# A change to a kernel

A Trainium2 kernel in raw Bass. Each change is traced through the code before it is run; then its result is given, and at the end why.

## The inputs

From the reference program:

~~~python
kernel_name = 'mk_adaln_d2_jaxref_r8_ca90e5'
~~~

The reference program's inputs, by name, type and shape:

~~~text
L0_attn_hidden_states: float32 [8, 256, 128]
L0_attn_Wq: float32 [128, 128]
L0_attn_bq: float32 [128]
L0_attn_Wv: float32 [128, 128]
L0_attn_bv: float32 [128]
L0_attn_anomaly_matrix: float32 [128, 128]
L0_ffn_router_w: float32 [128, 8]
L0_ffn_router_b: float32 [8]
L0_ffn_sw1: float32 [128, 256]
L0_ffn_sb1: float32 [256]
L0_ffn_sw2: float32 [256, 128]
L0_ffn_sb2: float32 [128]
L0_ffn_rw1: float32 [8, 128, 256]
L0_ffn_rb1: float32 [8, 256]
L0_ffn_rw2: float32 [8, 256, 128]
L0_ffn_rb2: float32 [8, 128]
L0_c: float32 [8, 128]
L0_wmod: float32 [128, 768]
L1_attn_Wq: float32 [128, 128]
L1_attn_bq: float32 [128]
L1_attn_Wk: float32 [128, 128]
L1_attn_bk: float32 [128]
L1_attn_Wv: float32 [128, 128]
L1_attn_bv: float32 [128]
L1_attn_temperature: float32 [16, 1, 1]
L1_ffn_gate_w: float32 [8, 128]
L1_ffn_w_gate: float32 [8, 128, 176]
L1_ffn_w_up: float32 [8, 128, 176]
L1_ffn_w_down: float32 [8, 176, 128]
L1_ffn_sw_gate: float32 [128, 176]
L1_ffn_sw_up: float32 [128, 176]
L1_ffn_sw_down: float32 [176, 128]
L1_ffn_shared_gate_w: float32 [1, 128]
L1_c: float32 [8, 128]
L1_wmod: float32 [128, 768]
~~~

## The kernel

This version passes the check below. Parts that the changes do not touch are left out, as marked.

~~~python
from contextlib import ExitStack
import concourse.bass as bass
from concourse import mybir
D = 128
B, S = 8, 256
TOK = B * S
NT = TOK // D
TPB = S // D
NP = B // 2
TPP = NT // NP
PT = TOK // NP
E = 8
H0 = 256
C0 = H0 // D
H1 = 176
F1 = (E + 1) * H1
C1 = -(-F1 // D)
FP = C1 * D
# ... lines 19 to 27 left out
WAVES = 2
QPW = NP // WAVES
TPW = NT // WAVES
# ... lines 31 to 34 left out
def two_block_adaln(nc, a, out, scratch):
# ... lines 36 to 38 left out
    with ExitStack() as ctx:
# ... lines 40 to 44 left out
        SC = sb("SC", [128, NT, D])
        AO = SC
        XT = sb("XT", [128, TOK])
# ... lines 48 to 64 left out
        ident = sb("ident", [128, 128])
        ones = sb("ones", [128, 128])
# ... lines 67 to 89 left out
        stage1 = tmp[:, :, :].rearrange("p r n -> p (r n)")[:, 0:FP]
# ... lines 91 to 98 left out
        with ExitStack() as ffn0:
# ... lines 100 to 104 left out
            tri = sb_ffn0("tri", [128, D])
            tab = sb_ffn0("tab", [128, NTAB])
            M = sb_ffn0("M", [128, WAVES, TPW + 1, E])
# ... lines 108 to 146 left out
        P = ctx.enter_context(nc.psum_tensor("P", [128, 8, PT], fp32))
        names = ["ld_c", "ld_i", "ld_mod0", "ld_mod1", "ld_b", "ld_w0", "ld_v0", "ld_up0", "ld_down0", "ld_w1", "silu_done",
                 "mod_ps", "mod_sb", "mod_done", "gates_ready", "gate_ps", "gate_sb", "rows_ready", "rows_out", "wt_clear",
# ... lines 150 to 153 left out
                 "zeroed", "stage_loaded", "w1_high", "w1_low",
# ... lines 155 to 157 left out
                 "q1_ps", "q1_sb", "kv_ps",
                 "kvs_ready", "s1_ps", "nm1_ready", "e1_ready", "rz_ready", "qs_ready", "c1_ps",
# ... lines 160 to 166 stand in the diff
        ld_x = [sem(f"ld_x{p}") for p in range(NP)]
        kv_out = [sem(f"kv_out{r}") for r in range(KVR)]
# ... lines 169 to 201 left out
        def _(sp):
# ... lines 203 to 244 left out
            sp.dma_start(scratch["gr"].rearrange("l b d -> b l d"), gr[:, :].rearrange("b (l d) -> b l d", l=3)
                         ).then_inc(s["rows_out"], 16)
            sp.wait_ge(s["rows_out"], 16)
# ... lines 248 to 259 left out
            def load_experts_1(w):
                sp.wait_ge(s["zeroed"], w + 1)
                if w < 2:
                    routed, shared = (("L1_ffn_w_gate", "L1_ffn_sw_gate"), ("L1_ffn_w_up", "L1_ffn_sw_up"))[w]
                    sp.dma_start(stage1[:, 0:E * H1].rearrange("p (e i) -> p e i", e=E),
                                 a[routed].rearrange("e d i -> d e i")).then_inc(s["stage_loaded"], 16)
                    sp.dma_start(stage1[:, E * H1:F1], a[shared]).then_inc(s["stage_loaded"], 16)
                else:
                    n = E * H1 // D
                    down = stage1.rearrange("p (c d) -> p c d", d=D)
                    sp.dma_start(down[:, 0:n, :],
                                 a["L1_ffn_w_down"].rearrange("e i d -> (e i) d").rearrange("(c p) d -> p c d", p=128)
                                 ).then_inc(s["stage_loaded"], 16)
                    sp.dma_start(down[:, n, :], a["L1_ffn_sw_down"][0:D, :]).then_inc(s["stage_loaded"], 16)
                    sp.dma_start(down[0:H1 - D, n + 1, :], a["L1_ffn_sw_down"][D:H1, :]
                                 ).then_inc(s["stage_loaded"], 16)
            def gates_store(p):
                sp.wait_ge(s["wt_sb"], NP + p + 1)
# ... lines 278 to 289 left out
            def tile_load(n):
                w, i = tile(n)
                if i == 0:
                    sp.wait_ge(scattered[w], 16 * 2 * TPW)
# ... lines 294 to 296 left out
            def tile_store(n):
                w, i = tile(n)
                sp.wait_ge(s["ty_sb"], n + 1)
# ... lines 300 to 317 left out
            def attention_out(b):
                sp.wait_ge(s["o1_ready"], GPB * (b + 1))
                for j in range(HPG):
                    dst = scratch["ao"][b * S:(b + 1) * S, :].rearrange(
                        "(g j d h) c -> j d g (h c)", j=HPG, d=DH, h=2)[j]
                    sp.dma_start(dst, O[32 * j:32 * j + DH, b % 2, :, :]).then_inc(ao_out[b % 2], 16)
                sp.wait_ge(ao_out[b % 2], 16 * HPG * (b // 2 + 1))
                if b >= 2:
                    sp.wait_ge(ao_in[b % 2], 16 * (b // 2))
                sp.dma_start(AO[:, TPB * b:TPB * b + TPB, :],
                             scratch["ao"][b * S:(b + 1) * S, :].rearrange("(t p) c -> p t c", p=128)
                             ).then_inc(ao_in[b % 2], 16)
# ... lines 330 to 335 left out
            for n in range(XGR, WAVES * TILES + 7):
# ... lines 337 to 340 left out
                if n - 4 == TILES + KV_AT + 1:
                    kv_store(0, 0)
# ... lines 343 to 361 stand in the diff
            for n in range(GR):
                gate_load(n)
            attention_out(B - 2)
            attention_out(B - 1)
            for n in range(GR, NP * C1):
# ... lines 367 to 374 left out
            store_rows(NP - 1)
            sp.wait_ge(stored, 16 * NP)
        @block.gpsimd
        def _(pool):
            nc.gpsimd.memset(ones[:, :], 1.0).then_inc(s["pool_const"], 1)
# ... lines 380 to 384 left out
            nc.gpsimd.memset(M[:, :, :, :], 0.0).then_inc(s["wt_clear"], 1)
            pool.wait_ge(s["pool_const"], 4)
            def root(k, p):
                pool.wait_ge(s[f"ve_ready{k}"], p + 1)
                ts = slice(TPP * p, TPP * p + TPP)
                nc.gpsimd.tensor_tensor(rstd[:, k, ts], ve[:, k, ts], mhalf[:, 0:TPP], ALU.pow
                                        ).then_inc(s[f"rstd_ready{k}"], 1)
# ... lines 392 to 401 left out
            def low_input(p):
                pool.wait_ge(s["xh_ready"], p + 1)
                nc.gpsimd.tensor_tensor(XL[:, p % 2, :], XT[:, cols(p)], XH[:, p % 2, :].bitcast(fp32), ALU.subtract
                                        ).then_inc(s["xl_ready"], 1)
            def scatter(w):
                pool.wait_ge(s["dest_ready"], w + 1)
# ... lines 408 to 423 stand in the diff
            def combine(p):
                pool.wait_ge(gathered[p % 2], 16 * 2 * TPP * (p // 2 + 1))
                pool.wait_ge(s["sy_read"], p + 1)
                pool.wait_ge(mrow_in[2], 16)
                ts = slice(TPP * p, TPP * p + TPP)
                for k in range(2):
# ... lines 430 to 443 stand in the diff
            root(0, 0)
            root(0, 1)
            norm(0)
            root(0, 2)
            norm(1)
            root(0, 3)
# ... lines 450 to 453 left out
            root(1, 0)
            for b in range(2, 4):
                add_attention0(b)
            root(1, 1)
            for b in range(4, 6):
                add_attention0(b)
            root(1, 2)
# ... lines 461 to 494 stand in the diff
                pool.wait_ge(s["w1_high"], 4 * w + q + 1)
                nc.gpsimd.tensor_tensor(WL[:, d], stage1[:, c], WH[:, d].bitcast(fp32), ALU.subtract
                                        ).then_inc(s["w1_low"], 1)
# ... lines 498 to 509 left out
            def attention_residual(b):
                ts = slice(TPB * b, TPB * b + TPB)
                pool.wait_ge(ao_in[b % 2], 16 * (b // 2 + 1))
                nc.gpsimd.tensor_tensor(AO[:, ts, :], AO[:, ts, :],
                                        mrow1[:, b, :].unsqueeze(1).broadcast_to([128, TPB, D]), ALU.mult
# ... lines 515 to 534 stand in the diff
                if g == 8:
                    clear(1)
                if g == 18:
                    clear(2)
                for w, quarters in enumerate(((4, 5, 6, 7), (11, 13, 15, 17), (23, 25, 26, 27))):
                    if g in quarters:
                        split(w, quarters.index(g))
# ... lines 542 to 547 left out
            for n in range(NP * C1):
# ... lines 549 to 557 left out
        def _(dve):
# ... lines 559 to 572 left out
            def ln_stats(k, p, half=None):
# ... lines 574 to 581 stand in the diff
                    last = v.bn_stats(st[:, t, :], X[:, t, :])
# ... lines 583 to 590 left out
            def ln_apply(k, p, half=None):
                dve.wait_ge(s[f"rstd_ready{k}"], p + 1)
                if k >= 1:
                    dve.wait_ge(s[f"xt_ps{k - 1}"], p + 1)
                if k == 2:
                    dve.wait_ge(scattered[p // QPW], 16 * 2 * TPW)
                for t in {None: tiles(p), 0: tiles(p)[0:2], 1: tiles(p)[2:4]}[half]:
                    last = v.tensor_scalar(SC[:, t, :], X[:, t, :], mv[:, k, t, 0:1],
                                           rstd[:, k, t:t + 1], ALU.subtract, ALU.mult)
                if half != 0:
                    last.then_inc(s[f"xn_ready{k}"], 1)
            def router_logits(l, p):
                n, n9, ts = NP * l + p, E + l, half(p)
                dve.wait_ge(s["r_ps"], n + 1)
                R = P[:, MISC, 0:TPP * n9].rearrange("p (t e) -> p t e", e=n9)
                if l == 0:
                    link(v.tensor_tensor(lg[:, ts, 0:E], R, rb0[:, :].unsqueeze(1).broadcast_to([128, TPP, E]), ALU.add))
                else:
                    link(v.tensor_copy(lg[:, ts, :], R))
                link(v.reduce_max(nmr[:, ts], lg[:, ts, 0:E], AX.X))
                if l == 1:
                    v.tensor_scalar(ld[:, ts, E], lg[:, ts, E], -1.0, None, ALU.mult)
                v.tensor_tensor(ld[:, ts, 0:E], lg[:, ts, 0:E],
                                nmr[:, ts].unsqueeze(2).broadcast_to([128, TPP, E]), ALU.subtract
                                ).then_inc(s["rd_ready"], 1)
            def router_weights(l, p, part):
# ... lines 617 to 663 left out
            def destinations(w):
# ... lines 665 to 672 stand in the diff
                link(v.tensor_tensor(upto[:, :, :], nt[:, :].unsqueeze(1).broadcast_to([128, E, E]),
# ... lines 674 to 676 left out
                link(v.scalar_tensor_tensor(out=place[:, :, :], in0=tbase[:, :].unsqueeze(1).broadcast_to([128, TPW, E]),
                                            scalar=float(D), in1=ranks, op0=ALU.mult, op1=ALU.add))
                link(v.tensor_tensor(spot[:, :, :, :], oh[:, :, :, :],
                                     place[:, :, :].unsqueeze(2).broadcast_to([128, TPW, 2, E]), ALU.mult))
# ... lines 681 to 686 left out
                v.tensor_scalar(wcol[:, w, 0:TILES], which[:, :], float(H0), None, ALU.mult
                                ).then_inc(s["wcol_ready"], 1)
            def shared_experts(p):
                dve.wait_ge(s["sy_ps"], p + 1)
                dve.wait_ge(mrow_in[2], 16)
                link(v.tensor_tensor(ysh[:, :].rearrange("p (b t d) -> p b t d", t=TPB, d=D),
                                     P[:, SIDE, :].rearrange("p (b t d) -> p b t d", t=TPB, d=D),
                                     mrow5[:, 2 * p:2 * p + 2, :].unsqueeze(2).broadcast_to([128, 2, TPB, D]), ALU.mult))
                v.tensor_tensor(X[:, pair(p), :], X[:, pair(p), :], ysh[:, :].rearrange("p (t d) -> p t d", d=D), ALU.add
                                ).then_inc(s["sy_read"], 1)
            def combine(p):
# ... lines 698 to 710 left out
                link(v.tensor_tensor(y, y, mrow5[:, 2 * p:2 * p + 2, :].unsqueeze(2).broadcast_to([128, 2, TPB, D]),
# ... lines 712 to 719 stand in the diff
                    dve.wait_ge(s["hg_ready"], n - 1)
                v.tensor_tensor(hb[:, n % 2, :], P[:, bank_h(n), 0:H0], B1[:, bass.ds(at, H0)], ALU.add
                                ).then_inc(s["hb_ready"], 1)
            def tile_out(n):
                dve.wait_ge(s["ty_ps"], n + 1)
                if n >= XGR:
                    dve.wait_ge(yg_out[n % XGR], 16 * (n // XGR))
                v.tensor_copy(yg[:, n % XGR, :], P[:, BANK_TY, 0:D]).then_inc(s["ty_sb"], 1)
# ... lines 728 to 734 stand in the diff
                    dve.wait_ge(s["z_ps"], p - 1)
# ... lines 736 to 741 left out
            def add_experts(p):
                dve.wait_ge(s["z_ps"], p + 1)
                v.tensor_tensor(X[:, pair(p), :], X[:, pair(p), :],
                                P[:, MISC, :].rearrange("p (t d) -> p t d", d=D), ALU.add
# ... lines 746 to 801 left out
            def maxima0(b):
                dve.wait_ge(s["s0_ps"], b + 1)
                ts = slice(TPB * b, TPB * b + TPB)
                v.tensor_reduce(nm0[:, ts], P[:, bank_s0(b), :].rearrange("p (i t) -> p i t", i=TPB),
                                AX.X, ALU.max, negate=True).then_inc(s["nm0_ready"], 1)
            def context0(b):
# ... lines 808 to 848 left out
            maxima0(2)
            unit_input(2)
            context0(0)
            squares_sum(3)
            maxima0(3)
            norms(3)
            context0(1)
            maxima0(4)
            unit_input(3)
            ln_stats(1, 0)
            values(2)
            context0(2)
# ... lines 861 to 895 stand in the diff
                w, i = tile(n)
                if n >= 3:
                    tile_out(n - 3)
# ... lines 899 to 920 stand in the diff
                        for k in range(2):
# ... lines 922 to 940 left out
            def outputs(g):
# ... lines 942 to 944 left out
                    dve.wait_ge(ao_out[b % 2], 16 * HPG * (b // 2))
# ... lines 946 to 952 stand in the diff
                if g + 1 < NG:
# ... lines 954 to 965 stand in the diff
                    if i == 15:
                        ln_stats(3, p)
                    if i == 16:
                        ln_apply(3, p)
                    if i == 21:
                        router_logits(1, p)
                    if 22 <= i < 25:
                        router_weights(1, p, i - 22)
# ... lines 974 to 977 left out
            router_weights(1, 1, 2)
# ... lines 979 to 1010 left out
        def _(act):
            sc = nc.scalar
            act.wait_ge(s["ld_c"], 16 * N_LD["ld_c"])
            sc.activation(scT[:, :, :], cT[:, :, :], ACT.Silu).then_inc(s["silu_done"], 1)
# ... lines 1015 to 1024 left out
            def squares(p):
                act.wait_ge(s["hh_ready"], 2 * p + 1)
                sc.activation(HH[:, cols(p)], XT[:, cols(p)], ACT.Square).then_inc(s["hh_ready"], 1)
            def queries0(p):
                act.wait_ge(s["q0_ps"], p + 1)
                sc.activation(qT[:, cols(p)], P[:, bank_q0[p], :], ACT.Identity, bias=b0q[:, :]).then_inc(s["q0_sb"], 1)
            def anomaly_queries(p):
                act.wait_ge(s["tq_ps"], p + 1)
                sc.activation(tqT[:, cols(p)], P[:, bank_tq[p], :], ACT.Copy, scale=D ** -0.5).then_inc(s["tq_sb"], 1)
            def modulate(k, p):
                l, m = ((0, 3), (1, 0), (1, 3))[k - 1]
                act.wait_ge(s[f"xt_ps{k}"], p + 1)
                for h in range(2):
                    b = 2 * p + h
                    last = sc.activation(XT[:, b * S:(b + 1) * S], P[:, MISC, h * S:(h + 1) * S], ACT.Identity,
                                         bias=mcol[:, l, m, b:b + 1], scale=mcol[:, l, m + 1, b:b + 1])
                last.then_inc(s[f"xt_sb{k}"], 1)
            def high_input(p):
                act.wait_ge(s["xt_sb3"], p + 1)
                if p >= 2:
                    act.wait_ge(s["u_ps"], (p - 1) * C1)
# ... lines 1046 to 1052 stand in the diff
                act.wait_ge(s["su_ps"], u + 1)
                if u >= 4:
                    act.wait_ge(s["sy_ps"], p - 1)
                if u == 3:
                    act.wait_ge(s["x0_ready"], B)
                sc.activation(hsh[:, (u + 2) % 4, :], P[:, bank_h(u), :], ACT.Gelu, bias=ub0[:, E, c:c + 1]
                              ).then_inc(s["su_ready"], 1)
            def tile_in(n):
# ... lines 1061 to 1063 left out
                sc.activation(xgt[:, n % 4, :], P[:, bank_x(n), 0:D], ACT.Copy).then_inc(s["xg_sb"], 1)
            def tile_hidden(n):
                act.wait_ge(s["hb_ready"], n + 1)
                if n >= 2:
                    act.wait_ge(s["hgt_ps"], n - 1)
                sc.activation(hg[:, n % 2, :], hb[:, n % 2, :], ACT.Gelu).then_inc(s["hg_ready"], 1)
            def tile_back(n):
                act.wait_ge(s["hgt_ps"], n + 1)
                if n >= 3:
                    act.wait_ge(s["ty_ps"], n - 2)
                sc.activation(hgt[:, n % 3, :], P[:, BANK_HT, 0:H0], ACT.Copy).then_inc(s["hgt_sb"], 1)
            def router_exp(l, p):
                act.wait_ge(s["rd_ready"], NP * l + p + 1)
                sc.activation(ex[:, half(p), 0:E + l], ld[:, half(p), 0:E + l], ACT.Exp).then_inc(s["rex_ready"], 1)
            def weights_out(l, p):
                n, n9 = NP * l + p, E + 1
                act.wait_ge(s["wt_ps"], n + 1)
                if l == 0 and p == 0:
                    act.wait_ge(filled, 16 * WAVES)
                if l == 0 and p >= 2:
                    act.wait_ge(s["sy_ps"], p - 1)
                sc.activation(WT[0:n9, p % 2, :], P[0:n9, MISC, :], ACT.Copy).then_inc(s["wt_sb"], 1)
# ... lines 1086 to 1091 left out
            def numerators_back(b):
                act.wait_ge(s["pt_ps"], b + 1)
                sc.activation(PRT[:, b, :, :], P[:, bank_pt(b), :].rearrange("p (j q) -> p j q", j=TPB),
                              ACT.Copy).then_inc(s["pt_sb"], 1)
# ... lines 1096 to 1122 left out
            anomaly_queries(3)
            modulate(1, 0)
# ... lines 1125 to 1139 stand in the diff
            def high_part(u, source):
                if u >= 3:
                    act.wait_ge(s["down_done"], u - 2)
                sc.activation(hidh[:, u % 3, :], source, ACT.Copy).then_inc(s["high_ready"], 1)
            act.wait_ge(s["ld_b"], 16 * N_LD["ld_b"])
# ... lines 1145 to 1159 stand in the diff
                if n + 1 < WAVES * TILES:
                    tile_in(n + 1)
# ... lines 1162 to 1177 stand in the diff
                    if i == KV_AT - 1:
                        queries_out(0)
            tile_back(WAVES * TILES - 1)
            for g in range(NG):
                for j in range(HPG):
# ... lines 1183 to 1185 left out
                    for h in range(2):
                        last = sc.activation(ex1(g, j)[:, h * S:(h + 1) * S],
                                             P[:, bank_s1(g, j), h * S:(h + 1) * S],
# ... lines 1189 to 1198 stand in the diff
                for p in range(2):
                    i = g - GPP * p
                    if i == 21:
                        router_exp(1, p)
                    if i == 25:
                        weights_out(1, p)
# ... lines 1205 to 1207 left out
            for n in range(NP * C1):
# ... lines 1209 to 1212 left out
                sc.activation(act_out[:, n % 3, :], P[:, bank_g(n), :], ACT.Silu).then_inc(s["gact_ready"], 1)
# ... lines 1214 to 1228 left out
        def _(pe):
            mm = nc.tensor.matmul
            reader = {}
            def claim(bank, who, value):
                if bank in reader:
                    pe.wait_ge(*reader[bank])
                reader[bank] = (s[who], value)
# ... lines 1236 to 1239 left out
            def modulation(k):
                l, m0, m1 = ((0, 0, 2), (0, 2, 6), (1, 0, 6))[k]
                for m in range(m0, m1):
                    at = mod_at[k] + (m - m0) * B
# ... lines 1244 to 1251 left out
            def transpose_tokens(k, p, bank):
                pe.wait_ge(s[f"xn_ready{k}"], p + 1)
                claim(bank, f"xt_sb{k}", p + 1)
                for i, t in enumerate(tiles(p)):
                    last = nc.tensor.transpose(P[:, bank, i * D:(i + 1) * D], SC[:, t, :], ident[:, :])
                last.then_inc(s[f"xt_ps{k}"], 1)
# ... lines 1258 to 1260 left out
            def gate_rows():
                for l, m in ((0, 2), (1, 2), (2, 5)):
                    at = ROWS_AT + l * D
# ... lines 1264 to 1278 left out
            def project_q0(p):
                pe.wait_ge(s["xt_sb0"], p + 1)
                claim(bank_q0[p], "q0_sb", p + 1)
                mm(P[:, bank_q0[p], :], w0q[:, :], XT[:, cols(p)], start=True, stop=True).then_inc(s["q0_ps"], 1)
# ... lines 1283 to 1288 left out
            def anomaly_queries(p):
                pe.wait_ge(s["q0_sb"], p + 1)
                claim(bank_tq[p], "tq_sb", p + 1)
                mm(P[:, bank_tq[p], :], w0a[:, :], qT[:, cols(p)], start=True, stop=True).then_inc(s["tq_ps"], 1)
# ... lines 1293 to 1308 left out
            def context0(b):
                pe.wait_ge(s["pt_sb"], b + 1)
                pe.wait_ge(s["v0_sb"], b // 2 + 1)
                claim(bank_c0(b), "c0_read", b + 1)
                for i in range(TPB):
                    for j in range(TPB):
                        last = mm(P[:, bank_c0(b), i * D:(i + 1) * D], PRT[:, b, j, i * D:(i + 1) * D],
                                  V[:, TPB * b + j, :], start=(j == 0), stop=(j == TPB - 1))
                last.then_inc(s["c0_ps"], 1)
            def route(l, p):
                n, n9, k = NP * l + p, E + l, (1, 3)[l]
                pe.wait_ge(s[f"xt_sb{k}"], p + 1)
                claim(MISC, "rd_ready", n + 1)
                for i, t in enumerate(tiles(p)):
                    last = mm(P[:, MISC, i * n9:(i + 1) * n9], XT[:, t * D:(t + 1) * D],
                              (rw0, rw1)[l][:, :], start=True, stop=True)
                last.then_inc(s["r_ps"], 1)
            def weights_back(l, p):
                n, n9 = NP * l + p, E + 1
                pe.wait_ge(s["w_ready"], n + 1)
                claim(MISC, "wt_sb", n + 1)
                for i, t in enumerate(tiles(p)):
                    last = nc.tensor.transpose(P[0:n9, MISC, i * D:(i + 1) * D],
                                               W[:, TPP * (p % 2) + i, 0:n9], ident[:, :])
                last.then_inc(s["wt_ps"], 1)
            def tokens_back(p):
                pe.wait_ge(s["y_sb"], p + 1)
                claim(MISC, "z_read", p + 1)
                for i in range(TPP):
                    last = nc.tensor.transpose(P[:, MISC, i * D:(i + 1) * D], yT[:, p % 2, i * D:(i + 1) * D],
                                               ident[:, :])
                last.then_inc(s["z_ps"], 1)
            def project_q(p):
                pe.wait_ge(s["xt_sb2"], p + 1)
                claim(MISC, "q1_sb", p + 1)
                mm(P[:, MISC, :], w1q[:, :], XT[:, cols(p)], start=True, stop=True).then_inc(s["q1_ps"], 1)
            def project_kv(n):
                claim(MISC, "kvs_ready", 2 * n + 2)
                for i in range(2):
                    t = 2 * n + i
                    last = mm(P[:, MISC, i * 2 * D:(i + 1) * 2 * D], XT[:, t * D:(t + 1) * D],
                              w1vk[:, :], start=True, stop=True)
# ... lines 1351 to 1368 stand in the diff
            def shared_ups(p):
                pe.wait_ge(s["xt_sb1"], p + 1)
                for c in range(C0):
                    u = C0 * p + c
                    claim(bank_h(u), "su_ready", u + 1)
                    mm(P[:, bank_h(u), :], W1[:, E * H0 + c * D:E * H0 + (c + 1) * D], XT[:, cols(p)],
                       start=True, stop=True).then_inc(s["su_ps"], 1)
            def shared_down(p):
                pe.wait_ge(s["su_ready"], C0 * (p + 1))
                pe.wait_ge(s["wt_sb"], p + 1)
                claim(SIDE, "sy_read", p + 1)
                for i in range(TPP):
                    for c in range(C0):
                        mm(P[:, SIDE, i * D:(i + 1) * D], hsh[:, (C0 * p + c + 2) % 4, i * D:(i + 1) * D],
                           W2[:, E * H0 + c * D:E * H0 + (c + 1) * D], start=(c == 0), stop=False)
                    last = mm(P[:, SIDE, i * D:(i + 1) * D], WT[:, p % 2, i * D:(i + 1) * D], db0[:, :],
                              start=False, stop=True)
                last.then_inc(s["sy_ps"], 1)
            def tile_transpose(n):
                pe.wait_ge(xg_in[n % XGR], 16 * (n // XGR + 1))
                claim(bank_x(n), "xg_sb", n + 1)
                nc.tensor.transpose(P[:, bank_x(n), 0:D], xg[:, n % XGR, :], ident[:, :]).then_inc(s["xg_ps"], 1)
# ... lines 1391 to 1395 left out
            def tile_turn(n):
                pe.wait_ge(s["hg_ready"], n + 1)
                claim(BANK_HT, "hgt_sb", n + 1)
                for c in range(C0):
                    last = nc.tensor.transpose(P[:, BANK_HT, c * D:(c + 1) * D], hg[:, n % 2, c * D:(c + 1) * D],
                                               ident[:, :])
                last.then_inc(s["hgt_ps"], 1)
            def tile_down(n, at):
                pe.wait_ge(s["hgt_sb"], n + 1)
                claim(BANK_TY, "ty_sb", n + 1)
                for c in range(C0):
                    last = mm(P[:, BANK_TY, 0:D], hgt[:, n % 3, c * D:(c + 1) * D],
                              W2[:, c * D:c * D + E * H0 + D][:, bass.ds(at, D)], start=(c == 0), stop=(c == C0 - 1))
                last.then_inc(s["ty_ps"], 1)
# ... lines 1410 to 1416 stand in the diff
            modulation(0)
            warm_up(10)
# ... lines 1419 to 1461 left out
            context0(2)
# ... lines 1463 to 1465 left out
            context0(3)
            anomaly_queries(3)
            transpose_tokens(1, 0, MISC)
            scores0(6)
            pe.wait_ge(s["ld_b"], 16 * N_LD["ld_b"])
            route(0, 0)
# ... lines 1472 to 1501 stand in the diff
            tile_transpose(0)
            for n in range(WAVES * TILES):
# ... lines 1504 to 1506 left out
                if n == TILES:
                    at[1] = wave_columns(1)
                tile_up(n, at[w][i])
                if n >= 1:
# ... lines 1511 to 1532 stand in the diff
                    if i == KV_AT - 1:
                        project_q(0)
                        project_kv(0)
                    if i == KV_AT:
                        project_kv(1)
            n = WAVES * TILES
            tile_turn(n - 1)
            for m in (n - 2, n - 1):
                tile_down(m, at[1][m - TILES])
            def scores(g, half):
# ... lines 1543 to 1545 left out
                for j in (2 * half, 2 * half + 1):
                    claim(bank_s1(g, j), "e1_ready", HPG * g + j + 1)
# ... lines 1548 to 1552 left out
            def context(g, h):
                if h == 0:
                    claim(BANK_C1, "o1_ready", g + 1)
                    pe.wait_ge(s["qs_ready"], g + 1)
                for j in range(HPG):
                    last = mm(P[32 * j:32 * j + 32, BANK_C1, 0:S],
# ... lines 1559 to 1565 left out
            for g in range(NG):
                for half in range(2):
                    if g + 1 < NG and (g, half) != (0, 0):
# ... lines 1569 to 1580 stand in the diff
                    i = g - GPP * p
                    if i == 17:
                        transpose_tokens(3, p, MISC)
                    if i == 19:
                        route(1, p)
                    if i == 25:
                        weights_back(1, p)
            for half in range(2):
                context(NG - 2, half)
            pe.wait_ge(s["w1_low"], 12)
            def gate_up(n):
# ... lines 1592 to 1594 left out
                claim(bank_u(n), "bc_read", n + 1)
                split_mm(bank_u(n), FP + i * D, D, XH[:, p % 2, :], XL[:, p % 2, :], True, True).then_inc(s["u_ps"], 1)
# ... lines 1597 to 1627 left out
            for n in range(NP * C1 - LAG, NP * C1):
                down1(n)
            tokens_back(NP - 1)
# ... lines 1631 to 1638 left out
ROWS_AT = D
BANK_WARM = 7
MISC = 7
# ... lines 1642 to 1651 stand in the diff
def bank_h(n):
# ... lines 1653 to 1706 left out
~~~

## The check

Each version is built for the chip and then run in the instruction-level simulator with its race detector on. The run must end, and the outputs must be finite and agree with the reference within bounds. A version can fail by a data race, a semaphore race, a deadlock, NaN or inf, wrong values, a read of memory that it has not written, or a refusal by the build. The simulator fills memory that was never written with NaN and refuses most reads of bytes that still belong to an earlier tile.

## Change 1, to the kernel above

~~~diff
--- before.py
+++ after.py
@@ -160,7 +160,7 @@
                  "o1_ready", "gated", "x1_ready", "v_step", "pool_const",
                  "m_ready", "rank_ps", "dest_ready", "wcol_ready", "rows_ps", "rows_sb",
                  "su_ps", "su_ready", "sy_ps", "sy_read", "xg_ps", "xg_sb", "th_ps", "hb_ready", "hg_ready",
-                 "hgt_ps", "hgt_sb", "ty_ps", "ty_sb", "mixed", "combined"]
+                 "hgt_ps", "hgt_sb", "ty_ps", "ty_sb", "mixed", "combined", "combined0"]
         for k in range(4):
             names += [f"ve_ready{k}", f"rstd_ready{k}", f"xn_ready{k}", f"xt_ps{k}", f"xt_sb{k}"]
         s = {n: sem(n) for n in names}
@@ -343,19 +343,19 @@
                 if n - 4 == TILES + KV_AT + 2:
                     kv_store(0, 1)
                     kv_load(0)
+            load_experts_1(0)
             kv_store(1)
             kv_load(1)
-            load_experts_1(0)
             attention_out(0)
             load_experts_1(1)
             attention_out(1)
             kv_store(2)
             kv_load(2)
             attention_out(2)
+            attention_out(3)
             kv_store(3)
             kv_load(3)
             load_experts_1(2)
-            attention_out(3)
             attention_out(B - 4)
             attention_out(B - 3)
             gates_store(0)
@@ -408,16 +408,27 @@
                 pool.wait_ge(s["rows_sb"], QPW * (w + 1))
                 pool.wait_ge(filled, 16 * WAVES)
                 for t in range(TPW):
+                    if w == 0 and t == 1:
+                        root(1, 3)
                     for k in range(2):
                         nc.gpsimd.indirect_dma_start(scratch["xe"][w], bass.IndirectOffsetOnAxis(dest[:, w, t, k:k + 1], 0),
                                                      SC[:, TPW * w + t, :], None).then_inc(scattered[w], 16)
+            def clear(w):
+                if w == 0:
+                    pool.wait_ge(s["sy_ps"], NP)
+                else:
+                    pool.wait_ge(s["w1_low"], 4 * w)
+                if w < 2:
+                    nc.gpsimd.memset(stage1[:, F1:FP], 0.0).then_inc(s["zeroed"], 1)
+                else:
+                    nc.gpsimd.memset(stage1[:, FP - D:FP], 0.0).then_inc(s["zeroed"], 1)
             def stored_tiles(w):
                 for r in range(XGR):
                     pool.wait_ge(yg_out[r], 16 * len([n for n in range(TILES * (w + 1)) if n % XGR == r]))
             def gather(p, t, k):
                 w = p // QPW
                 if p >= 2:
-                    pool.wait_ge(s["combined"], p - 1)
+                    pool.wait_ge(s[("combined0", "combined")[p - 2]], 1)
                 nc.gpsimd.indirect_dma_start(gath[:, p % 2, k, t * D:(t + 1) * D], None, scratch["xe"][w],
                                              bass.IndirectOffsetOnAxis(dest[:, w, TPP * (p % QPW) + t, k:k + 1], 0)
                                              ).then_inc(gathered[p % 2], 16)
@@ -430,14 +441,14 @@
                     y = gath[:, p % 2, k, :].rearrange("p (t d) -> p t d", d=D)
                     nc.gpsimd.tensor_tensor(y, y, tw0[:, ts, k].unsqueeze(2).broadcast_to([128, TPP, D]), ALU.mult
                                             ).then_inc(s["mixed"], 1)
-                pool.wait_ge(s["mixed"], 4 * (p - 2) + 2)
+                pool.wait_ge(s["mixed"], 4 * (p - 1) + 2)
                 nc.gpsimd.tensor_tensor(gath[:, p % 2, 0, :], gath[:, p % 2, 0, :], gath[:, p % 2, 1, :], ALU.add
                                         ).then_inc(s["mixed"], 1)
-                pool.wait_ge(s["mixed"], 4 * (p - 2) + 3)
+                pool.wait_ge(s["mixed"], 4 * (p - 1) + 3)
                 y = gath[:, p % 2, 0, :].rearrange("p (b t d) -> p b t d", t=TPB, d=D)
                 g = mrow5[:, 2 * p:2 * p + 2, :].unsqueeze(2).broadcast_to([128, 2, TPB, D])
                 nc.gpsimd.tensor_tensor(y, y, g, ALU.mult).then_inc(s["mixed"], 1)
-                pool.wait_ge(s["mixed"], 4 * (p - 2) + 4)
+                pool.wait_ge(s["mixed"], 4 * (p - 1) + 4)
                 nc.gpsimd.tensor_tensor(X[:, ts, :], X[:, ts, :],
                                         gath[:, p % 2, 0, :].rearrange("p (t d) -> p t d", d=D), ALU.add
                                         ).then_inc(s["combined"], 1)
@@ -461,34 +472,27 @@
             for b in range(6, B):
                 add_attention0(b)
             scatter(0)
-            root(1, 3)
             scatter(1)
+            clear(0)
             stored_tiles(0)
             for p in range(QPW):
                 for t in range(TPP):
                     for k in range(2):
                         gather(p, t, k)
-                if p == 0:
-                    root(2, 0)
+                    if p == 1 and t == 0:
+                        root(2, 0)
+            combine(1)
             def low_part(u, source):
                 pool.wait_ge(s["high_ready"], u + 1)
                 if u >= 3:
                     pool.wait_ge(s["down_done"], u - 2)
                 nc.gpsimd.tensor_tensor(hidl[:, u % 3, :], source, hidh[:, u % 3, :].bitcast(fp32), ALU.subtract
                                         ).then_inc(s["low_ready"], 1)
-            def clear(w):
-                if w == 0:
-                    pool.wait_ge(s["sy_ps"], NP)
+            def split(w, q):
+                pool.wait_ge(s["stage_loaded"], 16 * (2, 4, 7)[w])
+                if w == 0 and q == 0:
                     pool.wait_ge(s["ty_ps"], WAVES * TILES)
                     pool.wait_ge(s["hb_ready"], WAVES * TILES)
-                else:
-                    pool.wait_ge(s["w1_low"], 4 * w)
-                if w < 2:
-                    nc.gpsimd.memset(stage1[:, F1:FP], 0.0).then_inc(s["zeroed"], 1)
-                else:
-                    nc.gpsimd.memset(stage1[:, FP - D:FP], 0.0).then_inc(s["zeroed"], 1)
-            def split(w, q):
-                pool.wait_ge(s["stage_loaded"], 16 * (2, 4, 7)[w])
                 c = slice(q * FP // 4, (q + 1) * FP // 4)
                 d = slice(w * FP + q * FP // 4, w * FP + (q + 1) * FP // 4)
                 nc.gpsimd.tensor_copy(WH[:, d], stage1[:, c]).then_inc(s["w1_high"], 1)
@@ -515,20 +519,18 @@
                                         ).then_inc(s["gated"], 1)
                 pool.wait_ge(s["gated"], b + 1)
                 nc.gpsimd.tensor_tensor(X[:, ts, :], X[:, ts, :], AO[:, ts, :], ALU.add).then_inc(s["x1_ready"], 1)
-            clear(0)
             for g in range(NG):
-                if g == 1:
+                if g == 0:
                     root(2, 1)
-                if g == 0:
                     stored_tiles(1)
                 if g < 6:
                     p, n = 2 + g // 3, g % 3
                     for j in range(3 * n, min(3 * n + 3, 2 * TPP)):
                         gather(p, j // 2, j % 2)
-                if g in (4, 7):
-                    combine(2 + g // 7)
-                if g in (7, 11):
-                    root(2, 2 + g // 11)
+                if g in (4, 8):
+                    combine(1 + g // 4)
+                if g in (7, 13):
+                    root(2, 2 + g // 13)
                 if g in (15, 15 + GPP):
                     root(3, (g - 15) // GPP)
                 queries(g)
@@ -574,8 +576,8 @@
                 ts = {None: tiles(p), 0: tiles(p)[0:2], 1: tiles(p)[2:4]}[half]
                 if k == 1:
                     dve.wait_ge(s["x0_ready"], 2 * p + (1 if half == 0 else 2))
-                if k == 2 and p >= 2:
-                    dve.wait_ge(s["combined"], p + 1)
+                if k == 2 and p >= 1:
+                    dve.wait_ge(s["combined"], p)
                 if k == 3:
                     dve.wait_ge(s["x1_ready"], 2 * p + (1 if half == 0 else 2))
                 for t in ts:
@@ -665,8 +667,8 @@
                 dve.wait_ge(s["rank_ps"], w + 1)
                 if w == 0:
                     dve.wait_ge(s["ld_b"], 16 * N_LD["ld_b"])
-                ranks = P[:, SIDE, 0:TPW * E].rearrange("p (t e) -> p t e", e=E)
-                count = P[:, SIDE, TPW * E:(TPW + 1) * E]
+                ranks = P[:, bank_rank[w], 0:TPW * E].rearrange("p (t e) -> p t e", e=E)
+                count = P[:, bank_rank[w], TPW * E:(TPW + 1) * E]
                 link(v.tensor_tensor(over[:, :, :], count.unsqueeze(2).broadcast_to([128, E, E]),
                                      tab[:, 0:E].unsqueeze(1).broadcast_to([128, E, E]), ALU.is_gt))
                 link(v.reduce_sum(nt[:, :], over[:, :, :], AX.X))
@@ -712,8 +714,8 @@
                                      ALU.mult))
                 v.tensor_tensor(X[:, pair(p), :], X[:, pair(p), :],
                                 gath[:, p % 2, 0, :].rearrange("p (t d) -> p t d", d=D), ALU.add
-                                ).then_inc(s["combined"], 1)
-                dve.wait_ge(s["combined"], p + 1)
+                                ).then_inc(s["combined0"], 1)
+                dve.wait_ge(s["combined0"], 1)
             def bias(n, at):
                 dve.wait_ge(s["th_ps"], n + 1)
                 if n >= 2:
@@ -728,7 +730,8 @@
             def wave_columns(w):
                 dve.wait_ge(s["wcol_ready"], w + 1)
                 return nc.values_load_multi_w_load_instructions(wcol[0:1, w, 0:TILES], [mybir.EngineType.DVE],
-                                                                min_val=0, max_val=E * H0)[1]
+                                                                min_val=0, max_val=E * H0,
+                                                                skip_runtime_bounds_check_because=COUNTED)[1]
             def gate_experts(p):
                 dve.wait_ge(s["down_done"], C1 * (p + 1))
                 if p >= 2:
@@ -861,35 +864,42 @@
             maxima0(5)
             ln_apply(1, 0)
             context0(3)
+            ln_stats(1, 1)
             maxima0(6)
             dve.wait_ge(s["ld_b"], 16 * N_LD["ld_b"])
             router_logits(0, 0)
             values(3)
-            ln_stats(1, 1)
+            ln_apply(1, 1)
+            context0(4)
+            maxima0(7)
             router_weights(0, 0, 0)
             router_weights(0, 0, 1)
             router_weights(0, 0, 2)
-            context0(4)
-            maxima0(7)
-            ln_apply(1, 1)
+            router_logits(0, 1)
             context0(5)
-            router_logits(0, 1)
-            context0(6)
             router_weights(0, 1, 0)
             router_weights(0, 1, 1)
             router_weights(0, 1, 2)
+            ln_stats(1, 2)
+            context0(6)
+            destinations(0)
             context0(7)
-            ln_stats(1, 2)
             ln_apply(1, 2)
-            destinations(0)
             ln_stats(1, 3)
             ln_apply(1, 3)
+            shared_experts(0)
             router_logits(0, 2)
-            shared_experts(0)
+            shared_experts(1)
             router_weights(0, 2, 0)
             router_weights(0, 2, 1)
             router_weights(0, 2, 2)
-            shared_experts(1)
+            router_logits(0, 3)
+            router_weights(0, 3, 0)
+            router_weights(0, 3, 1)
+            router_weights(0, 3, 2)
+            shared_experts(2)
+            destinations(1)
+            shared_experts(3)
             dve.wait_ge(s["ld_w1"], 16 * N_LD["ld_w1"])
             at = wave_columns(0)
             for n in range(WAVES * TILES):
@@ -899,22 +909,11 @@
                 if n == TILES:
                     at = wave_columns(1)
                 bias(n, at[i])
-                if w == 0:
-                    if i == 1:
-                        router_logits(0, 3)
-                    if i in (3, 4, 5):
-                        router_weights(0, 3, i - 3)
-                    if i == 7:
-                        shared_experts(2)
-                    if i == 11:
-                        destinations(1)
-                    if i == 13:
-                        shared_experts(3)
                 if w == 1:
                     if i == COMBINE_AT:
                         combine(0)
                         ln_stats(2, 0)
-                    if i == COMBINE_AT + 1:
+                    if i == COMBINE_AT + 3:
                         ln_apply(2, 0)
                     if i == KV_AT - 1:
                         dve.wait_ge(s["ld_w1"], 16 * N_LD["ld_w1"])
@@ -946,7 +945,6 @@
                 v.tensor_copy(O[:, b % 2, g % GPB, :], P[:, BANK_C1, 0:S]).then_inc(s["o1_ready"], 1)
             maxima(0, 0)
             maxima(0, 1)
-            combine(1)
             for g in range(NG):
                 if g >= 3:
                     outputs(g - 3)
@@ -954,12 +952,12 @@
                     maxima(g + 1, 0)
                 if g >= 1:
                     denominators(g - 1)
-                if g in (0, 6, 10):
-                    ln_stats(2, (1, 2, 3)[(0, 6, 10).index(g)])
-                if g in (1, 7, 11):
-                    ln_apply(2, (1, 2, 3)[(1, 7, 11).index(g)])
-                if g in (3, 4, 9, 10, 13, 14):
-                    n = (3, 4, 9, 10, 13, 14).index(g)
+                if g in (0, 7, 13):
+                    ln_stats(2, LATE[(0, 7, 13).index(g)])
+                if g in (1, 8, 14):
+                    ln_apply(2, LATE[(1, 8, 14).index(g)])
+                if g in (4, 5, 12, 13, 18, 19):
+                    n = (4, 5, 12, 13, 18, 19).index(g)
                     kv(TPP + 2 * n, TPP + 2 * n + 1)
                 for p in range(2):
                     i = g - GPP * p
@@ -1046,7 +1044,7 @@
                 sc.activation(XH[:, p % 2, :], XT[:, cols(p)], ACT.Copy).then_inc(s["xh_ready"], 1)
             def rows_out(p):
                 act.wait_ge(s["rows_ps"], p + 1)
-                sc.activation(SC[:, TPP * p:TPP * p + TPP, :], P[:, SIDE, :].rearrange("p (t d) -> p t d", d=D), ACT.Copy
+                sc.activation(SC[:, TPP * p:TPP * p + TPP, :], P[:, bank_rows[p], :].rearrange("p (t d) -> p t d", d=D), ACT.Copy
                               ).then_inc(s["rows_sb"], 1)
             def shared_up(u):
                 p, c = divmod(u, C0)
@@ -1125,15 +1123,14 @@
             numerators(6)
             router_exp(0, 0)
             numerators_back(5)
+            modulate(1, 1)
             numerators(7)
-            modulate(1, 1)
             numerators_back(6)
-            weights_out(0, 0)
             rows_out(0)
             router_exp(0, 1)
+            weights_out(0, 0)
             numerators_back(7)
             rows_out(1)
-            weights_out(0, 1)
             def queries_out(p):
                 act.wait_ge(s["q1_ps"], p + 1)
                 sc.activation(qT[:, cols(p)], P[:, MISC, :], ACT.Identity, bias=b1q[:, :]).then_inc(s["q1_sb"], 1)
@@ -1145,15 +1142,21 @@
             act.wait_ge(s["ld_w1"], 16 * N_LD["ld_w1"])
             shared_up(0)
             shared_up(1)
+            weights_out(0, 1)
             modulate(1, 2)
             shared_up(2)
             shared_up(3)
             modulate(1, 3)
+            router_exp(0, 2)
             shared_up(4)
             shared_up(5)
-            router_exp(0, 2)
+            router_exp(0, 3)
+            rows_out(2)
+            weights_out(0, 2)
             shared_up(6)
             shared_up(7)
+            rows_out(3)
+            weights_out(0, 3)
             tile_in(0)
             for n in range(WAVES * TILES):
                 w, i = tile(n)
@@ -1162,16 +1165,6 @@
                 if n >= 1:
                     tile_back(n - 1)
                 tile_hidden(n)
-                if w == 0:
-                    if i == 2:
-                        router_exp(0, 3)
-                    if i == 3:
-                        rows_out(2)
-                    if i == 5:
-                        weights_out(0, 2)
-                    if i == 9:
-                        rows_out(3)
-                        weights_out(0, 3)
                 if w == 1:
                     if i == KV_AT - 2:
                         modulate(2, 0)
@@ -1189,10 +1182,10 @@
                                              ACT.Exp, bias=nm1[:, g % 4, j, h:h + 1], accum_out=Z1[:, g % 4, j, h:h + 1])
                     last.then_inc(s["e1_ready"], 1)
                     if j == HPG - 1:
-                        if g in (2, 8, 12):
-                            modulate(2, (1, 2, 3)[(2, 8, 12).index(g)])
-                        if g in (3, 9, 13):
-                            queries_out((1, 2, 3)[(3, 9, 13).index(g)])
+                        if g in (2, 10, 16):
+                            modulate(2, LATE[(2, 10, 16).index(g)])
+                        if g in (4, 12, 18):
+                            queries_out(LATE[(4, 12, 18).index(g)])
                         if g in (18, 18 + GPP):
                             modulate(3, (g - 18) // GPP)
                             high_input((g - 18) // GPP)
@@ -1351,18 +1344,18 @@
                 last.then_inc(s["kv_ps"], 1)
             def rows_back(p):
                 pe.wait_ge(s["xt_sb1"], p + 1)
-                claim(SIDE, "rows_sb", p + 1)
+                claim(bank_rows[p], "rows_sb", p + 1)
                 for i, t in enumerate(tiles(p)):
-                    last = nc.tensor.transpose(P[:, SIDE, i * D:(i + 1) * D], XT[:, t * D:(t + 1) * D], ident[:, :])
+                    last = nc.tensor.transpose(P[:, bank_rows[p], i * D:(i + 1) * D], XT[:, t * D:(t + 1) * D], ident[:, :])
                 last.then_inc(s["rows_ps"], 1)
             def ranks(w):
                 pe.wait_ge(s["m_ready"], QPW * (w + 1))
                 pe.wait_ge(s["ld_b"], 16 * N_LD["ld_b"])
-                claim(SIDE, "wcol_ready", w + 1)
+                claim(bank_rank[w], "wcol_ready", w + 1)
                 n = TPW + 1
-                mm(P[:, SIDE, 0:n * E], tri[:, :], M[:, w, :, :].rearrange("p t e -> p (t e)"), start=True, stop=False)
+                mm(P[:, bank_rank[w], 0:n * E], tri[:, :], M[:, w, :, :].rearrange("p t e -> p (t e)"), start=True, stop=False)
                 for t in range(TPW):
-                    last = mm(P[:, SIDE, (t + 1) * E:n * E].rearrange("p (t e) -> p t e", e=E), ones[:, :],
+                    last = mm(P[:, bank_rank[w], (t + 1) * E:n * E].rearrange("p (t e) -> p t e", e=E), ones[:, :],
                               M[:, w, t, :].unsqueeze(1).broadcast_to([128, TPW - t, E]),
                               start=False, stop=(t == TPW - 1))
                 last.then_inc(s["rank_ps"], 1)
@@ -1410,7 +1403,8 @@
             def wave_columns(w):
                 pe.wait_ge(s["wcol_ready"], w + 1)
                 return nc.values_load_multi_w_load_instructions(wcol[0:1, w, 0:TILES], [mybir.EngineType.PE],
-                                                                min_val=0, max_val=E * H0)[1]
+                                                                min_val=0, max_val=E * H0,
+                                                                skip_runtime_bounds_check_because=COUNTED)[1]
             pe.wait_ge(s["pool_const"], 1)
             warm_up(22)
             pe.wait_ge(s["silu_done"], 1)
@@ -1472,30 +1466,38 @@
             project_v0(3)
             transpose_numerators(5)
             context0(4)
+            transpose_tokens(1, 1, MISC)
             scores0(7)
-            transpose_tokens(1, 1, MISC)
             transpose_numerators(6)
+            rows_back(0)
+            route(0, 1)
             context0(5)
-            route(0, 1)
             weights_back(0, 0)
             transpose_numerators(7)
-            rows_back(0)
+            rows_back(1)
             context0(6)
+            ranks(0)
             context0(7)
-            rows_back(1)
-            weights_back(0, 1)
             pe.wait_ge(s["ld_up0"], 16 * N_LD["ld_up0"])
             shared_ups(0)
-            ranks(0)
+            weights_back(0, 1)
             transpose_tokens(1, 2, MISC)
             shared_ups(1)
             pe.wait_ge(s["ld_down0"], 16 * N_LD["ld_down0"])
             shared_down(0)
             transpose_tokens(1, 3, MISC)
-            shared_ups(2)
             route(0, 2)
             shared_down(1)
+            shared_ups(2)
+            route(0, 3)
+            rows_back(2)
+            weights_back(0, 2)
             shared_ups(3)
+            rows_back(3)
+            shared_down(2)
+            weights_back(0, 3)
+            ranks(1)
+            shared_down(3)
             at = {w: None for w in range(WAVES)}
             at[0] = wave_columns(0)
             pe.wait_ge(s["ld_w1"], 16 * N_LD["ld_w1"])
@@ -1511,22 +1513,6 @@
                     tile_turn(n - 1)
                 if n >= 2:
                     tile_down(n - 2, at[(n - 2) // TILES][(n - 2) % TILES])
-                if w == 0:
-                    if i == 1:
-                        route(0, 3)
-                    if i == 2:
-                        rows_back(2)
-                    if i == 4:
-                        weights_back(0, 2)
-                    if i == 6:
-                        shared_down(2)
-                    if i == 8:
-                        rows_back(3)
-                        weights_back(0, 3)
-                    if i == 10:
-                        ranks(1)
-                    if i == 12:
-                        shared_down(3)
                 if w == 1:
                     if i == KV_AT - 2:
                         transpose_tokens(2, 0, MISC)
@@ -1569,12 +1555,12 @@
                         scores(g + 1, half)
                     if g >= 2:
                         context(g - 2, half)
-                if g in (1, 7, 11):
-                    transpose_tokens(2, (1, 2, 3)[(1, 7, 11).index(g)], MISC)
-                if g in (2, 8, 12):
-                    project_q((1, 2, 3)[(2, 8, 12).index(g)])
-                if g in (2, 3, 8, 9, 12, 13):
-                    project_kv(2 + (2, 3, 8, 9, 12, 13).index(g))
+                if g in (1, 9, 15):
+                    transpose_tokens(2, LATE[(1, 9, 15).index(g)], MISC)
+                if g in (3, 11, 17):
+                    project_q(LATE[(3, 11, 17).index(g)])
+                if g in (3, 4, 11, 12, 17, 18):
+                    project_kv(2 + (3, 4, 11, 12, 17, 18).index(g))
                 if g == 9:
                     pe.wait_ge(s["ld_w1"], 16 * N_LD["ld_w1"])
                 for p in range(2):
@@ -1642,10 +1628,14 @@
 BANK_C1 = 6
 bank_y1 = [5, 4, 5, 4]
 SIDE = 6
+bank_rows = [6, 6, 5, 5]
+bank_rank = [6, 4]
 BANK_HT = 4
 BANK_TY = 5
-COMBINE_AT = 14
+COMBINE_AT = 12
 KV_AT = 18
+COUNTED = "H0 times how many of the E experts end at or below a tile"
+LATE = [1, 2, 3]
 NTAB = E + E * E + TILES
 def bank_x(n):
     return n % 2
~~~

### Trace

1. The hunks in order:
   - Names: adds semaphore `combined0`.
   - SP: `load_experts_1(0)` moves before `kv_store(1)`, and `attention_out(3)` before `kv_store(3)`.
   - Pool: `root(1, 3)` enters `scatter(0)`. `clear` moves and loses its `ty_ps`/`hb_ready` waits to `split`. `gather` waits on `combined0` or `combined`. `combine` uses a new `mixed` base, and `combine(1)` comes to Pool. The combines and roots get new g.
   - DVE: `ln_stats` gets a new `combined` wait, ranks come from `bank_rank`, `combine(0)` signals `combined0`, and `wave_columns` gains an argument. Router, shared and destination work leaves the tile loop. kv and LN of layer 1 move to later g.
   - ACT and PE: matching reorders, with `bank_rows=[6,6,5,5]` and `bank_rank=[6,4]`. `project_q` goes to g=3,11,17 and `project_kv` to g=3,4,11,12,17,18.
   - Constants: `COMBINE_AT=12`, `COUNTED`, `LATE`.

2. Sizes: NT=16, NP=4, TPP=4, QPW=2, FP=13*128=1664, F1=1584. DVE runs `router_weights(1, 1, 2)` right after its g loop, and that is i=24 for p=1. So NG = GPP+24, which with NG = 4*GPP gives GPP=8 and NG=32.

3. Do the `mixed` counts agree with Pool combines for p=1,2,3? Each combine gives 4 increments: two multiplies, the add, and the gate multiply. p=1 waits 2,3,4 and p=3 waits 10,11,12. These match the running totals.

4. Is a `gath` slot overwritten early? Gather p=2 uses slot 0 and waits `combined0`>=1, which DVE `combine(0)` raises on its last read. Gather p=3 uses slot 1 and waits `combined`>=1, raised by Pool `combine(1)`'s last instruction. `ln_stats(2, p)` waits `combined`>=p, giving 1,2,3. The three combines raise it in that order, so both slots hold.

5. Can `root(2, 0)`, placed among the p=1 gathers, block its own producer? It needs `ln_stats(2, 0)`, which follows DVE `combine(0)`, which of Pool's gathers needs only those of p=0. Those are already issued. `ln_apply(2, 0)` now runs at 12+3=15, the old 14+1.

6. Does the reordered preamble cycle?
   - PE `ranks(0)` claims bank 6 after `rows_sb` 2. ACT reaches `rows_out(1)` after `numerators_back(7)`, whose transpose precedes on PE.
   - DVE `destinations(0)` precedes `context0(7)`, as `ranks(0)` precedes it on PE.
   - `ln_apply(1, 3)` needs `root(1, 3)` inside `scatter(0)`, which needs `dest_ready` 1 and `rows_sb` 2, both earlier.
   - PE `route(0, 2)`, `shared_down(1)`, `shared_ups(2)`, `route(0, 3)` meet DVE `router_logits(0, 2)`, `shared_experts(1)`, `router_weights(0, 2, ...)`, `router_logits(0, 3)` in compatible order.
   - ACT `weights_out(0, 3)` needs `sy_ps` 2, from `shared_down(1)`.
   
   No cycle appears.

7. Banks 5 and 4 for `rows_back(2)`, `rows_back(3)` and `ranks(1)`: `claim` covers both entry and exit, since `tile_down` claims 5 after `rows_sb` 4 and `tile_turn` claims 4 after `wcol_ready` 2. The Trainium skill's PSUM page asks for guarding by bank × quadrant; these claims guard whole banks.

8. Early `clear(0)`: it waits `sy_ps` 4, then writes stage1 columns 1584..1663. The weight overwrite through `WH` keeps the `ty_ps` and `hb_ready` waits in `split(0, 0)`. Which other names share `tmp` is in left-out lines, so nothing is decided from it.

9. Layer 1, pair 1. PE g=3 issues `project_q(1)` then `project_kv(2)`, which waits ACT `queries_out(1)` at g=4. ACT's exps of g=4 need scores(4), issued at PE g=3 before these. PE g=4 issues scores(5), then `project_kv(3)` waits `kvs_ready` 6, from DVE kv at g=4. Of PE's g=4 work DVE g=4 needs only scores(5) first, so it proceeds. Pair 2 at g=11,12 has the same shape.

10. Pair 3: what else uses MISC at g=17? PE g=17 runs scores(18) and context(15), then `project_q(3)`, then `project_kv(2 + 4)` = `project_kv(6)`. That one records `claim(MISC, "kvs_ready", 2 * n + 2)` = 14. Then `i = g - GPP * p` is 17 for p=0, and `if i == 17: transpose_tokens(3, p, MISC)` runs in this same iteration. Its `claim` executes `pe.wait_ge(kvs_ready, 14)` before PE can leave g=17.

11. Who raises `kvs_ready` to 14? Project 6 covers tiles 12 and 13. On DVE the list `(4, 5, 12, 13, 18, 19)` gives n=4 at g=18, so `kv(TPP + 8, TPP + 9)` = `kv(12, 13)`. Earlier kv calls cover tiles up to 11 only, which is a count of 12.

12. Can DVE reach kv in g=18? Its body first runs `if g + 1 < NG: maxima(g + 1, 0)`, which is `maxima(19, 0)`, since 19 < 32. That reads the scores of group 19. On PE, `scores(g + 1, half)` for group 19 is issued at g=18, behind the blocked transpose. Could PE be a group further ahead? The guard `(g, half) != (0, 0)` shows only scores(1, 0) hoisted before the loop, so group 19 is not issued early. The body of `maxima` is left out, but it has to wait for these scores, as `maxima0` waits `s0_ps`.

13. The ring is therefore: PE g=17 transpose waits for DVE `kv(12, 13)`; DVE is held by `maxima(19, 0)`; that needs PE scores(19), behind the transpose. Each engine's stream takes its waits in program order, so nothing passes the block. Before the change, pair 3's last `project_kv` was at PE g=13 and kv at DVE g=14. The g=17 transpose then found its bank free.

14. Remaining places: SP `attention_out(3)` waits `o1_ready` 16, from DVE `outputs(15)` at g=18 before maxima, which is not itself circular. `skip_runtime_bounds_check_because=COUNTED` is a builder argument that nothing printed contradicts.

15. The ring in step 13 depends on no timing, so it is certain on every schedule. The `tmp` sharing in step 8 is only a possibility. The run is expected to stop in the attention loop of layer 1, with PE at g=17 and DVE at g=18.

Verdict before the run: it deadlocks (chance of passing: 6 in 100).

### Result

The version deadlocked.

~~~text
DeadlockException: Deadlock detected!
simulate(): machine quiescent with 25 timeline(s) still parked — deadlock:
  core 0 I-1090: parked on SemWait { wait: SyncWait { sync_type: semaphore, id: 170, ant_name: Some("rz_ready"), wait_mode: sem_ge_imm, wait_value: Some(18), wait_reg: None }, receive_overhead_ns: 8 }
  core 0 I-2794: parked on SemWait { wait: SyncWait { sync_type: semaphore, id: 167, ant_name: Some("s1_ps"), wait_mode: sem_ge_imm, wait_value: Some(78), wait_reg: None }, receive_overhead_ns: 7 }
  core 0 I-427: parked on SemWait { wait: SyncWait { sync_type: semaphore, id: 166, ant_name: Some("kvs_ready"), wait_mode: sem_ge_imm, wait_value: Some(13), wait_reg: None }, receive_overhead_ns: 0 }
  core 0 I-4356: parked on SemWait { wait: SyncWait { sync_type: semaphore, id: 218, ant_name: Some("xt_ps3"), wait_mode: sem_ge_imm, wait_value: Some(1), wait_reg: None }, receive_overhead_ns: 8 }
  core 0 I-7140: parked on SemWait { wait: SyncWait { sync_type: semaphore, id: 166, ant_name: Some("kvs_ready"), wait_mode: sem_ge_imm, wait_value: Some(14), wait_reg: None }, receive_overhead_ns: 29 }
[cut]
~~~

## Trying a fix

Steps 10 to 13: `kvs_ready` 14 is PE's claim, `s1_ps` 78 = 4 * 19 + 2 is DVE's `maxima(19, 0)`. The printout is cut. Shifting pair 3's whole chain two groups finishes its `kv` by DVE g=17 and keeps layer 1's final stages in place.

~~~diff
--- before.py
+++ after.py
@@ -530,6 +530,6 @@
                 if g in (4, 8):
                     combine(1 + g // 4)
-                if g in (7, 13):
-                    root(2, 2 + g // 13)
+                if g in (7, 11):
+                    root(2, 2 + g // 11)
                 if g in (15, 15 + GPP):
                     root(3, (g - 15) // GPP)
@@ -953,10 +953,10 @@
                 if g >= 1:
                     denominators(g - 1)
-                if g in (0, 7, 13):
-                    ln_stats(2, LATE[(0, 7, 13).index(g)])
-                if g in (1, 8, 14):
-                    ln_apply(2, LATE[(1, 8, 14).index(g)])
-                if g in (4, 5, 12, 13, 18, 19):
-                    n = (4, 5, 12, 13, 18, 19).index(g)
+                if g in (0, 7, 11):
+                    ln_stats(2, LATE[(0, 7, 11).index(g)])
+                if g in (1, 8, 12):
+                    ln_apply(2, LATE[(1, 8, 12).index(g)])
+                if g in (4, 5, 12, 13, 16, 17):
+                    n = (4, 5, 12, 13, 16, 17).index(g)
                     kv(TPP + 2 * n, TPP + 2 * n + 1)
                 for p in range(2):
@@ -1183,8 +1183,8 @@
                     last.then_inc(s["e1_ready"], 1)
                     if j == HPG - 1:
-                        if g in (2, 10, 16):
-                            modulate(2, LATE[(2, 10, 16).index(g)])
-                        if g in (4, 12, 18):
-                            queries_out(LATE[(4, 12, 18).index(g)])
+                        if g in (2, 10, 14):
+                            modulate(2, LATE[(2, 10, 14).index(g)])
+                        if g in (4, 12, 16):
+                            queries_out(LATE[(4, 12, 16).index(g)])
                         if g in (18, 18 + GPP):
                             modulate(3, (g - 18) // GPP)
@@ -1556,10 +1556,10 @@
                     if g >= 2:
                         context(g - 2, half)
-                if g in (1, 9, 15):
-                    transpose_tokens(2, LATE[(1, 9, 15).index(g)], MISC)
-                if g in (3, 11, 17):
-                    project_q(LATE[(3, 11, 17).index(g)])
-                if g in (3, 4, 11, 12, 17, 18):
-                    project_kv(2 + (3, 4, 11, 12, 17, 18).index(g))
+                if g in (1, 9, 13):
+                    transpose_tokens(2, LATE[(1, 9, 13).index(g)], MISC)
+                if g in (3, 11, 15):
+                    project_q(LATE[(3, 11, 15).index(g)])
+                if g in (3, 4, 11, 12, 15, 16):
+                    project_kv(2 + (3, 4, 11, 12, 15, 16).index(g))
                 if g == 9:
                     pe.wait_ge(s["ld_w1"], 16 * N_LD["ld_w1"])
~~~

PE's g=17 transpose then waits for `kvs_ready` 16, raised by DVE at g=17 behind `maxima(18, 0)`, whose scores PE issues earlier in g=17. Pair 3's own transpose at g=13 likewise waits for 12, raised at DVE g=13. `root(2, 3)` at g=11 follows `combine(3)` at g=8. The remaining risk is a race or wait in left-out lines, or a fault of the `tmp` sharing that the deadlock hid; a pass is likely. Chance of passing: 82 in 100.

The patched version passed the check.

The run confirms that both waits on `MISC` around g=13 and g=17 resolve and that no `tmp` fault shows in the simulator; the patched version was not run on a chip. The patch cures the ring. Pair 3's `kv` gives up two of the five groups by which the change had delayed it (it moves from g=18, 19 to 16, 17; before the change it was at 13, 14), and pair 2's last projection now sits one group before pair 3's transpose. The four hunks passed together; none was tested alone.

## Why change 1 failed

The deciding rule is that a stream stops at its unmet wait, and that `claim` waits for the last recorded reader of the bank; the second is in the code, and the parked waits in the message fit the first. A chip would hang too (not run): the Trainium skill on debugging hangs names unsatisfiable semaphore waits as a cause.

The trace in hindsight. The prediction before the first run was right, and steps 10 to 13 decided it. Step 12 inferred the wait inside the left-out body of `maxima`; the message's `s1_ps` value settles it. Step 2 derived NG=32 and GPP=8 from the router parts, and nothing contradicts it. Step 8 left open what shares `tmp`; the patched version keeps the early `clear(0)` and passes, so the simulator's check accepts it, which says nothing final about a chip. Step 7 did not weigh `bank_h`, whose mapping is left out. The patched version also keeps the `mixed` counts, bank tables and reordered preamble of steps 3, 6 and 7.

To carry over. When work is moved in a kernel whose engines share one PSUM bank through a recorded-reader wait, list every user of that bank in PE's new issue order. For each wait, check that the engine freeing the bank does not first need, directly or through another engine, something PE issues after that wait.
